# Rescheduling of the last PV group, the max transpose behind it, and the three evacuations of the transposed activations from the two shared PSUM banks

A Trainium2 kernel in raw Bass, reviewed for correctness before it was run.

## The reference

~~~python
import numpy as np
import jax
import jax.numpy as jnp
def _softmax(x, axis=-1):
    return jax.nn.softmax(x, axis=axis)
def _gelu(x):
    return jax.nn.gelu(x, approximate=True)
def _silu(x):
    return jax.nn.silu(x)
def _sigmoid(x):
    return jax.nn.sigmoid(x)
def _layernorm(x, axis=-1, eps=1e-05):
    m = jnp.mean(x, axis=axis, keepdims=True)
    v = jnp.var(x, axis=axis, keepdims=True)
    return (x - m) / jnp.sqrt(v + eps)
def _scatter_add(tgt, idx, src, axis=0):
    return tgt.at[idx].add(src)
def _segment_sum(src, seg, n):
    return jax.ops.segment_sum(src, seg, n)
kernel_name = 'mk_prb_d1_jaxref_r4_aef46f'
def setup_inputs(seed: int=0):
    np.random.seed(seed)
    _w = jnp.asarray
    def _L0_attn_setup():
        import jax, jax.numpy as jnp
        import numpy as np
        import math
        D_MODEL = 256
        N_HEADS = 16
        BASE = 2500
        B, T = (8, 256)
        def hope_bias(pos_independent, T, d_model, n_heads, base):
            dim = d_model // 2
            pos = np.arange(dim, dtype=np.float64)
            freqs_np = 1.0 / base ** (pos / dim)
            active = int(np.sum(freqs_np * 2 * math.pi * T >= 1.0))
            active = min(active, dim - d_model // 4)
            freqs = jnp.asarray(freqs_np[:active], dtype=jnp.float32)
            d = jnp.arange(-(T - 1), T, dtype=jnp.float32)
            theta = d[:, None] * freqs[None, :]
            pv_high = jnp.cos(theta) + jnp.sin(theta)
            latter = dim - active
            pv_const = pos_independent[:latter].sum(axis=-1)
            pv = jnp.concatenate([pv_high, jnp.broadcast_to(pv_const[None, :], (2 * T - 1, latter))], axis=1)
            pairs_per_head = dim // n_heads
            per_head = pv.reshape(2 * T - 1, n_heads, pairs_per_head).sum(axis=-1)
            idx = jnp.arange(T)[:, None] - jnp.arange(T)[None, :] + (T - 1)
            return per_head[idx]
        key = jax.random.key(seed)
        ks = jax.random.split(key, 6)
        d = D_MODEL
        return {'x': jax.random.normal(ks[0], (B, T, d), dtype=jnp.float32), 'w_qkv': jax.random.normal(ks[1], (3 * d, d), dtype=jnp.float32) * 0.02, 'b_qkv': jnp.zeros((3 * d,), dtype=jnp.float32), 'w_proj': jax.random.normal(ks[2], (d, d), dtype=jnp.float32) * 0.02, 'b_proj': jnp.zeros((d,), dtype=jnp.float32), 'pos_independent': jax.random.normal(ks[3], (d // 4, 2), dtype=jnp.float32)}
    _L0_attn_in = _L0_attn_setup()
    def _L0_ffn_setup():
        import jax, jax.numpy as jnp
        import numpy as np
        FEATURES = 256
        D_IN = 256
        def fp8_gemm_optimized(x, input_scale, kernel, kernel_scale):
            s_in = input_scale[0]
            s_k = kernel_scale[0]
            x_q = (x.astype(jnp.float32) / s_in).astype(jnp.float8_e4m3fn)
            k_q = (kernel.astype(jnp.float32) / s_k).astype(jnp.float8_e4m3fn)
            y = jnp.dot(x_q.astype(jnp.float32), k_q.astype(jnp.float32), preferred_element_type=jnp.float32)
            return y * (s_in * s_k)
        key = jax.random.key(seed)
        kx, kk, kb = jax.random.split(key, 3)
        x = jax.random.normal(kx, (4, 2048, D_IN), dtype=jnp.float32)
        limit = np.sqrt(6.0 / (D_IN + FEATURES)).astype(np.float32)
        kernel = jax.random.uniform(kk, (D_IN, FEATURES), dtype=jnp.float32, minval=-limit, maxval=limit).astype(jnp.bfloat16)
        input_scale = jnp.ones((1,), dtype=jnp.float32)
        kernel_scale = jnp.ones((1,), dtype=jnp.float32)
        bias = jnp.zeros((FEATURES,), dtype=jnp.bfloat16)
        return {'x': x, 'kernel': kernel, 'input_scale': input_scale, 'kernel_scale': kernel_scale, 'bias': bias}
    _L0_ffn_in = _L0_ffn_setup()
    _d = {'L0_attn_x': _L0_attn_in['x'], 'L0_attn_w_qkv': _L0_attn_in['w_qkv'], 'L0_attn_b_qkv': _L0_attn_in['b_qkv'], 'L0_attn_w_proj': _L0_attn_in['w_proj'], 'L0_attn_b_proj': _L0_attn_in['b_proj'], 'L0_attn_pos_independent': _L0_attn_in['pos_independent'], 'L0_ffn_kernel': _L0_ffn_in['kernel'], 'L0_ffn_input_scale': _L0_ffn_in['input_scale'], 'L0_ffn_kernel_scale': _L0_ffn_in['kernel_scale'], 'L0_ffn_bias': _L0_ffn_in['bias']}
    _x0 = _d['L0_attn_x']
    _d['L0_attn_x'] = jax.random.normal(jax.random.fold_in(jax.random.key(seed), 1), (16, 512, 256), dtype=_x0.dtype)
    del _x0
    return _d
def reference(L0_attn_x, L0_attn_w_qkv, L0_attn_b_qkv, L0_attn_w_proj, L0_attn_b_proj, L0_attn_pos_independent, L0_ffn_kernel, L0_ffn_input_scale, L0_ffn_kernel_scale, L0_ffn_bias):
    def _L0_attn_ref(x, w_qkv, b_qkv, w_proj, b_proj, pos_independent):
        import jax, jax.numpy as jnp
        import numpy as np
        import math
        D_MODEL = 256
        N_HEADS = 16
        BASE = 2500
        B, T = (8, 256)
        def hope_bias(pos_independent, T, d_model, n_heads, base):
            dim = d_model // 2
            pos = np.arange(dim, dtype=np.float64)
            freqs_np = 1.0 / base ** (pos / dim)
            active = int(np.sum(freqs_np * 2 * math.pi * T >= 1.0))
            active = min(active, dim - d_model // 4)
            freqs = jnp.asarray(freqs_np[:active], dtype=jnp.float32)
            d = jnp.arange(-(T - 1), T, dtype=jnp.float32)
            theta = d[:, None] * freqs[None, :]
            pv_high = jnp.cos(theta) + jnp.sin(theta)
            latter = dim - active
            pv_const = pos_independent[:latter].sum(axis=-1)
            pv = jnp.concatenate([pv_high, jnp.broadcast_to(pv_const[None, :], (2 * T - 1, latter))], axis=1)
            pairs_per_head = dim // n_heads
            per_head = pv.reshape(2 * T - 1, n_heads, pairs_per_head).sum(axis=-1)
            idx = jnp.arange(T)[:, None] - jnp.arange(T)[None, :] + (T - 1)
            return per_head[idx]
        Bm, Tm, C = x.shape
        H = N_HEADS
        hd = C // H
        qkv = x @ w_qkv.T + b_qkv
        qkv = qkv.reshape(Bm, Tm, 3, H, hd).transpose(2, 0, 3, 1, 4)
        q, k, v = (qkv[0], qkv[1], qkv[2])
        att = jnp.einsum('bhqd,bhkd->bhqk', q, k) / jnp.sqrt(jnp.float32(hd))
        bias = hope_bias(pos_independent, Tm, C, H, BASE)
        att = att + bias.transpose(2, 0, 1)[None]
        causal = jnp.tril(jnp.ones((Tm, Tm), dtype=bool))
        att = jnp.where(causal[None, None], att, -jnp.inf)
        att = jax.nn.softmax(att, axis=-1)
        out = jnp.einsum('bhqk,bhkd->bhqd', att, v)
        out = out.transpose(0, 2, 1, 3).reshape(Bm, Tm, C)
        return out @ w_proj.T + b_proj
    def _L0_ffn_ref(x, kernel, input_scale, kernel_scale, bias):
        import jax, jax.numpy as jnp
        import numpy as np
        FEATURES = 256
        D_IN = 256
        def fp8_gemm_optimized(x, input_scale, kernel, kernel_scale):
            s_in = input_scale[0]
            s_k = kernel_scale[0]
            x_q = (x.astype(jnp.float32) / s_in).astype(jnp.float8_e4m3fn)
            k_q = (kernel.astype(jnp.float32) / s_k).astype(jnp.float8_e4m3fn)
            y = jnp.dot(x_q.astype(jnp.float32), k_q.astype(jnp.float32), preferred_element_type=jnp.float32)
            return y * (s_in * s_k)
        dtype = jnp.bfloat16
        x = x.astype(dtype)
        orig_shape = x.shape
        x2 = x.reshape(-1, x.shape[-1])
        y = fp8_gemm_optimized(x2, input_scale, kernel, kernel_scale)
        y = y.astype(dtype) + bias
        return y.reshape(orig_shape[:-1] + (FEATURES,))
    x = L0_attn_x
    xn = _layernorm(x, axis=-1)
    x = x + _L0_attn_ref(xn, L0_attn_w_qkv, L0_attn_b_qkv, L0_attn_w_proj, L0_attn_b_proj, L0_attn_pos_independent) + _L0_ffn_ref(xn, L0_ffn_kernel, L0_ffn_input_scale, L0_ffn_kernel_scale, L0_ffn_bias)
    return x
_drawn_inputs = setup_inputs
def setup_inputs(seed=0):
    import zlib
    import numpy as np
    out = dict(_drawn_inputs(seed))
    spreads = {'L0_attn_b_qkv': (0.0, 0.37), 'L0_attn_b_proj': (0.0, 0.1)}
    factors = {'L0_attn_pos_independent': 8.0}
    for name, (base, spread) in spreads.items():
        noise = np.random.default_rng([zlib.crc32(name.encode()), seed]).standard_normal(out[name].shape)
        drawn = base * np.exp(spread * noise) if base else spread * noise
        out[name] = jnp.asarray(drawn.astype(out[name].dtype))
    for name, factor in factors.items():
        out[name] = (out[name] * factor).astype(out[name].dtype)
    return out
~~~

## The kernel before

This version passed the check below.

Parts that the change does not touch are left out, as marked.

~~~python
import itertools
from contextlib import ExitStack
import numpy as np
import concourse.bass as bass
from concourse import mybir
P = 128
B, T, C = 16, 512, 256
H, HD = 16, 16
TT = T // P
CT = C // P
G = 4
HU = H // G
BASE = 2500
EPS = 1e-5
PAIRS = H // 2
ROWS = 4
SLOTS = 12
CHUNKS = 12
ROW = G * SLOTS
WJ = [T - P * j for j in range(TT)]
LAST_SLOT = [3, 7, 11]
QUERY_TILES = [(3,)] * 4 + [(2,)] * 4 + [(1, 0)] * 4
PV_AT = [(1, 0), (2, 3), (3, 3), (0, 3)]
PV_REST_AT = {0: (1, 3)}
MT_AT, FIRST_MT_AT = [(0, 3), (1, 3), (2, 3), (3, 3)], (0, 5)
QK_AT = [(0, 6), (0, 9), (1, 6), (1, 9)]
V_AT = [(2, 6), (2, 9)]
FF_AT = [(2, 0), (2, 0)]
PJ_AT = [(3, 0), (3, 6)]
T_AT, FIRST_T_AT = (3, 9), (0, 1)
OUT_AT = 4
FIRST_MT_OUT_AT = (0, 6)
MAX_AT, FIRST_MAX_AT = 2, (0, 4)
QK_HI_AT, QK_LO_AT = [(0, 6), (0, 9), (1, 6), (1, 9)], [(0, 7), (0, 10), (1, 7), (1, 10)]
V_OUT_AT = [(2, 6), (2, 9)]
AH_AT = [(2, 2), (2, 3)]
FF_OUT_AT = [(2, 0), (2, 1)]
RESULT_AT = [(3, 1), (3, 6)]
NORM_AT = [(3, 1), (3, 3), (3, 4), (3, 6)]
XH_AT, FIRST_XH_AT = [(3, 9), (3, 10)], [(0, 2), (0, 2)]
XL_AT, FIRST_XL_AT = [(3, 10), (0, 0)], [(0, 3), (0, 3)]
INVERT_AT, LAST_INVERT_AT = (0, 8), (3, 8)
STATS_AT, AGGR_AT = [(1, 3), (1, 3), (1, 6), (1, 6)], (1, 7)
MAGIC_AT = [(2, 3), (2, 6), (2, 9)]
EARLY = 4
FIRST_UNIT = [[(1 + n // CHUNKS, n % CHUNKS) for n in range(EARLY + a, EARLY + e)]
              for a, e in [(2 * k, 2 * k + 2) for k in range(8)] + [(16 + k, 17 + k) for k in range(4)]]
FIRST_CHUNKS = [0, 1, 4, 5, 8, 9, 2, 3, 6, 7, 10, 11]
KINDS = ("PV", "MT", "QK", "V", "FF", "PJ", "T")
ORDER = [(KINDS[kind], i) for _, kind, i in sorted((at, kind, i) for kind, ats in enumerate(
    (PV_AT, MT_AT, QK_AT, V_AT, FF_AT, PJ_AT, [T_AT, T_AT])) for i, at in enumerate(ats))]
assert len(ORDER) % 2 == 0
MISC_BANK = {job: n % 2 for n, job in enumerate(ORDER)}
MASKED = -1.0e30
LEAST = -3.0e38
Q_HI, K_HI = slice(0, 2), slice(0, 3, 2)
Q_LO, K_LO = 2, 1
E4_LEAST = 2.0 ** -6
E4_MAGIC = 1.5 * 2.0 ** 20
E4_OVER = float(np.finfo(np.float32).max / np.float32(464.0))
F32 = mybir.dt.float32
F32R = mybir.dt.float32r
BF16 = mybir.dt.bfloat16
I32 = mybir.dt.int32
ALU = mybir.AluOpType
ACT = mybir.ActivationFunctionType
AX_X = mybir.AxisListType.X
AX_XY = mybir.AxisListType.XY
def due(jobs, g, k, lag=0):
    return [i for i, (jg, jk) in enumerate(jobs) if SLOTS * jg + jk == SLOTS * g + k - lag]
def position_tables():
    dim = C // 2
    freqs = (1.0 / BASE ** (np.arange(dim, dtype=np.float64) / dim))[: dim - C // 4].astype(np.float32)
    angle = np.arange(T, dtype=np.float64)[None, :] * freqs.astype(np.float64)[:, None]
    c, s = np.cos(angle).reshape(8, 8, T), np.sin(angle).reshape(8, 8, T)
    q = np.concatenate([c, s], axis=1).reshape(P, T)
    k = np.concatenate([c - s, c + s], axis=1).reshape(P, T)
    return [a.reshape(4, 32, T).swapaxes(0, 1).reshape(P, T).astype(np.float32) for a in (q, k)]
def build(nc, x, w_qkv, b_qkv, w_proj, b_proj, pos, ffn_w, s_in, s_k, ffn_b, feat_q, feat_k, out):
    with ExitStack() as ctx:
        def sb(name, shape, dt):
            return ctx.enter_context(nc.sbuf_tensor(name, shape, dt))
        def ps(name, shape):
            return ctx.enter_context(nc.psum_tensor(name, shape, F32))
        def sem(name):
            return ctx.enter_context(nc.semaphore(name))
        STK = sb("stacks", [P, PAIRS, 2, T], F32R)
        EXT = sb("low_features", [P, PAIRS // 2, 2, T], F32R)
        PROBS = sb("probs", [P, HU * (T + sum(WJ))], F32)
        X = sb("x_ring", [P, 4, TT, C], F32)
        XN = sb("xn", [P, TT, C], F32)
        XH = sb("xnT_hi", [P, CT, T], F32R)
        XL = sb("xnT_lo", [P, CT, T], F32R)
        QKP = sb("qk_parts", [P, 2, ROWS, 2, T], F32R)
        VA = sb("v_ones", [P, TT, H, HD, 2], F32)
        VS = sb("v_rows", [P, TT, C], F32)
        OT = sb("out_T", [P, T], F32)
        AS = sb("attn", [P, 2, CT, T], F32)
        DEN = sb("denominators", [P, T // 8], F32)
        RDEN = sb("denominators_inv", [P, T // 8], F32)
        AH = sb("attn_hi", [P, CT, T], F32R)
        AL = sb("attn_lo", [P, CT, T], F32R)
        XB = sb("xnT_bf16", [P, CT, T], BF16)
        QZ = sb("quant_work", [P, 2, CT, T], F32)
        QT, QM = QZ[:, 0], QZ[:, 1]
        QE = XN[:, :, :].rearrange("p t c -> p (t c)").rearrange("p (a n) -> p a n", n=T)
        XQ = sb("xq", [P, CT, T], BF16)
        Y1 = XB[:, :, :].rearrange("p a n -> p (a n)").rearrange("p (t c) -> p t c", c=C)
        MX = sb("row_max", [P, 2, 72], F32)
        MTS = sb("neg_max_T", [HU * 2 * TT, 2, P], F32R)
        ST6 = sb("bn_six", [P, TT, 6], F32)
        MV = sb("mean_var", [P, TT, 2], F32)
        VE = sb("var_eps", [P, TT], F32)
        RSTD = sb("rstd", [P, TT], F32)
        NH = sb("neg_half", [P, TT], F32)
        NM = sb("neg_mean", [P, TT], F32)
        NMR = sb("neg_mean_rstd", [P, TT], F32)
        WH = sb("w_qkvT_hi", [P, CT, 3 * C], F32R)
        WL = sb("w_qkvT_lo", [P, CT, 3 * C], F32R)
        PH = sb("w_projT_hi", [P, CT, C], F32R)
        PL = sb("w_projT_lo", [P, CT, C], F32R)
        KQ = sb("ffn_w_q", [P, CT, C], BF16)
        IDF = sb("ident_f32", [P, P], F32)
        NID = sb("neg_ident_f32", [P, P], F32)
        CMQ = sb("causal_mask_q", [P, T], BF16)
        BQ = sb("b_qkv", [P, 6], F32)
        BP = sb("b_proj", [P, C], F32)
        BF = sb("b_ffn", [P, C], BF16)
        SC = sb("ffn_scales", [P, 5], F32)
        POS = sb("pos_col", [P, 1], F32)
        HEAD = sb("same_head", [P, P], F32)
        ROWC = sb("rows_of_head", [P, 4], F32)
        CSUM = sb("const_bias", [P, 2], F32)
        CPART = sb("const_bias_parts", [P, 5, 2], F32)
        CLO = sb("const_bias_hi", [P, 2], F32R)
        RB = QE
# ... lines 137 to 143 left out
        SB_ = [ps(f"score_{i}", [P, 512]) for i in "abc"]
        STB = [ps(f"scoreT_{i}", [P, 512]) for i in "abc"]
        MBS = [ps("misc_a", [P, 512]), ps("misc_b", [P, 512])]
# ... lines 147 to 180 left out
        t_ready = sem("xnT_in_psum")
        xb_ready = sem("xnT_bf16_written")
        xh_ready = sem("xnT_hi_written")
        xl_ready = sem("xnT_lo_written")
        qk_ready = sem("qk_in_psum")
        qh_ready = sem("qk_hi_written")
        ql_ready = sem("qk_lo_written")
        stack_loaded = [sem(f"stack{g}_loaded") for g in range(G)]
        max_loaded = [sem(f"max{g}_in_stack") for g in range(G)]
# ... lines 190 to 240 left out
        def qk_part(m, part):
            at = ((Q_HI, Q_LO), (K_HI, K_LO))[m % 2][part]
            return QKP[:, m // 2, at, m % 2, :]
        def misc_of(kind, i):
            return MBS[MISC_BANK[kind, i]]
        def probs_slot(g, k):
# ... lines 247 to 270 left out
        recips = nc.dram_tensor("recips", (H, T), F32, kind="Internal").ap()
        def attn_row(b):
            return AS[:, bass.ds(b % 2, 1), :, :].rearrange("p o a n -> p (o a) n")
        def x_slot(b):
            return X[:, bass.ds(b % 4, 1), :, :].rearrange("p o t c -> p (o t) c")
        block = ctx.enter_context(nc.Block())
        @block.sync
        def _(sp):
# ... lines 279 to 285 left out
            def load_max(b, g):
                sp.wait_ge(mts_ready, 4 * b + g + 1)
                send_max(sp, g)
            def regroup(b, g, early):
                if g == 0 and not early:
                    wait_alone(sp, (w_loaded, 16), (al_ready, b), (rc_ready, b), (ot_ready, 4 * b + g + 1))
                else:
                    sp.wait_ge(ot_ready, 4 * b + g + 1)
                send_attn(sp, b, g)
            def store_recips(b):
# ... lines 296 to 343 left out
            load_low_features(0)
            sp.wait_ge(ql_ready, 2)
            for u, loaded in enumerate((first_pair, stack_loaded[0])):
                sp.dma_start(STK[:, u, :, :].bitcast(F32), QKP[pair_rows(u), 0, :, :, :].bitcast(F32)).then_inc(loaded, 16)
            load_stack(0, 1)
            sp.wait_ge(ql_ready, 4)
            sp.wait_ge(const_made, 2)
            load_stack(0, 2)
            load_low_features(1)
            def store_out(b):
                sp.wait_ge(out_ready, 2 * (b + 1))
                sp.dma_start(out[bass.ds(b - 1, 1), :, :].rearrange("o (t p) c -> p (o t) c", p=P),
                             x_slot(b + 3)).then_inc(out_stored, 16)
            def body(b, first, last, load):
# ... lines 358 to 371 left out
                if not last:
                    wait_alone(sp, (w_loaded, 16), (st_ready, ROW * b + SLOTS),
                               (ql_ready, 4 * (b + 1) + 2))
                    load_stack(b + 1, 0)
                load_max(b, 2)
# ... lines 377 to 382 left out
                if not last:
                    wait_alone(sp, (w_loaded, 16), (st_ready, ROW * b + 3 * SLOTS),
                               (ql_ready, 4 * (b + 1) + 4))
                    load_stack(b + 1, 2)
                if not last:
                    load_max(b + 1, 0)
                regroup(b, 2, first)
                if not first and not last:
                    store_out(b)
            body(0, True, False, True)
            with sp.Fori(1, B - 2) as b:
                body(b, False, False, True)
            body(B - 2, False, False, False)
            body(B - 1, False, True, False)
            store_recips_of(0, 12, B)
            spread_recips_of(0, 12, B, rb_loaded)
            store_recips_of(12, 16, B + 1)
            spread_recips_of(12, 16, B + 1, rb_last)
            store_out(B - 1)
            for i in range(2):
                sp.wait_ge(out_ready, 2 * B + 2 * i + 2)
                sp.dma_start(out[B - 1:B, 2 * P * i:2 * P * i + 2 * P, :].rearrange("o (t p) c -> p (o t) c", p=P),
                             x_slot(B - 1)[:, 2 * i:2 * i + 2, :]).then_inc(out_stored, 16)
            sp.wait_ge(out_stored, 16 * (B + 2))
        @block.tensor
        def _(pe):
            mm = nc.tensor.matmul
            bank_read = [None, None]
            def done(kind, i, b):
                return {"V": (vs_ready, 2 * b + i + 3), "T": (xl_ready, 2 * b + i + 5),
                        "QK": (ql_ready, 4 * b + i + 5), "FF": (y1_ready, 2 * b + i + 1),
                        "PV": (ot_ready, 4 * b + (i + 1) % G), "PJ": (out_ready, 2 * b + i + 1), "MT": (mts_ready, 4 * b + i + 2)}[kind]
            def misc(kind, i, b):
                n = MISC_BANK[kind, i]
                if bank_read[n]:
                    pe.wait_ge(*bank_read[n])
                bank_read[n] = done(kind, i, b)
                return MBS[n]
            def split3(o, a, b_, n):
                (ah, al), (bh, bl) = a, b_
                for ct in range(CT):
                    for i, (l, r) in enumerate(((ah, bh), (ah, bl), (al, bh))):
                        last = mm(o, l(ct), r(ct), start=(ct == 0 and i == 0), stop=(ct == CT - 1 and i == 2))
                return last
            def job_T(b, ct):
                if ct == 0:
                    pe.wait_ge(xn_ready, TT * (b + 1))
                bank = misc("T", ct, b - 2)
                for t in range(TT):
                    last = nc.tensor.transpose(bank[:, P * t:P * t + P], XN[:, t, P * ct:P * ct + P], IDF[:, :])
                last.then_inc(t_ready, 1)
            def job_QK(b, m):
                col = P * [0, 2, 1, 3][m]
                if m == 0:
                    pe.wait_ge(xl_ready, 2 * (b + 1))
                bank = misc("QK", m, b - 1)
                split3(bank[:, :], (lambda ct: WH[:, ct, col:col + P], lambda ct: WL[:, ct, col:col + P]),
                       (lambda ct: XH[:, ct, :], lambda ct: XL[:, ct, :]), T).then_inc(qk_ready, 1)
            def by_tokens(bank, i, ah, al, bh, bl):
                for t in (2 * i, 2 * i + 1):
                    o = bank[:, C * (t % 2):C * (t % 2) + C]
                    last = split3(o, (lambda ct: ah[:, ct, P * t:P * t + P], lambda ct: al[:, ct, P * t:P * t + P]),
                                  (bh, bl), C)
                return last
            def job_V(b, i):
                by_tokens(misc("V", i, b - 1), i, XH, XL, lambda ct: WH[:, ct, 2 * C:3 * C], lambda ct: WL[:, ct, 2 * C:3 * C]) \
                    .then_inc(v_ready, 1)
            def job_PJ(b, i):
                if i == 0:
                    pe.wait_ge(al_ready, b + 2)
                by_tokens(misc("PJ", i, b + 1), i, AH, AL, lambda ct: PH[:, ct, :], lambda ct: PL[:, ct, :]).then_inc(pj_ready, 1)
            def job_FF(b, i):
                if i == 0:
                    pe.wait_ge(xq_ready, b + 1)
                    pe.wait_ge(kq_made, 1)
                bank = misc("FF", i, b)
                for t in (2 * i, 2 * i + 1):
                    for ct in range(CT):
                        last = mm(bank[:, C * (t % 2):C * (t % 2) + C], XQ[:, ct, P * t:P * t + P], KQ[:, ct, :],
                                  start=(ct == 0), stop=(ct == CT - 1))
                last.then_inc(ff_ready, 1)
            def job_MT(b, g):
                pe.wait_ge(mh_done, 4 * b + g + 1)
                bank = misc("MT", (g - 1) % G, b if g else b - 1)
                for part, ident in enumerate((IDF, NID)):
                    last = mm(bank[0:HU * 2 * TT, 0:P], MX[:, g % 2, 32 * part:32 * part + 32], ident[:, :],
                              start=(part == 0), stop=(part == 1))
                last.then_inc(mt_ready, 1)
            def scores(b, g, c, n=None):
                early = n is not None
                n = CHUNKS * g + c if n is None else n
                rows, u = rows_of(HU * g + (c % 4 ^ 1))
                if c == 0 and not early:
# ... lines 476 to 487 left out
            def scores_T(b, g, k, first):
# ... lines 489 to 494 left out
                if n >= 3 or not first:
                    pe.wait_ge(exp_done, ROW * b + n - 2)
                tiles = [k // 4] if k < 8 else [2, 3]
                o = 0
                for j in tiles:
                    bank = STB[n % 3][:, o:o + WJ[j]]
                    o += WJ[j]
                    last = mm(bank, STK[rows, u, 1, P * j:P * j + P], STK[rows, u, 0, P * j:T], start=True, stop=(g >= 2))
                    if g < 2:
                        yield
                        last = mm(bank, EXT[rows, u, 1, P * j:P * j + P], EXT[rows, u, 0, P * j:T],
                                  start=False, stop=True)
                    if j == tiles[-1]:
                        last.then_inc(st_ready, 1)
                    yield
            def in_turn(*streams):
                streams = list(streams)
                while streams:
                    streams = [x for x in streams if next(x, streams) is not streams]
            def pv(b, g, tiles, then):
                if 0 in tiles:
                    if g == 0:
                        pe.wait_ge(va_ready, b + 1)
                    misc("PV", g, b if g < 3 else b + 1)
                elif then:
                    job_MT(*then)
                bank = misc_of("PV", g)
                for j in tiles:
                    pe.wait_ge(mask_done, 12 * b + 3 * g + min(j, 2) + 1)
                    for i in range(HU):
                        last = mm(bank[32 * i:32 * i + 32, P * j:T],
                                  VA[:, j, HU * g + i, :, :].rearrange("p d a -> p (d a)"),
                                  probs(g, j)[:, i, :], start=(j == 0), stop=(j == TT - 1))
                    if j == 0 and then:
                        job_MT(*then)
                if TT - 1 in tiles:
                    last.then_inc(pv_done, 1)
            pe.sem_inc(pj_ready, 2)
            def warm(n, bank):
                for _ in range(n):
                    mm(bank[:, :], CMQ[:, 0:P], CMQ[:, :], start=True, stop=True)
            pe.wait_ge(ident_steps, 5)
            warm(8, SB_[0])
            pe.wait_ge(w_loaded, 16)
            for ct in range(CT):
                for m in range(4):
                    last = nc.tensor.transpose(by_pairs(SB_[ct][:, P * m:P * m + P]), w_raw[:, m, P * ct:P * ct + P], IDF[:, :])
                last.then_inc(setup_T, 1)
            pe.wait_ge(head_made, 3)
            pe.wait_ge(feat_raw, 48)
            mm(STB[1][:, 0:2], HEAD[:, :], POS[:, 0:1].broadcast_to([P, 2]), start=True, stop=True).then_inc(csum_ready, 1)
            warm(4, STB[2])
            for ct in range(CT):
                job_T(0, ct)
            warm(3, STB[2])
            pe.wait_ge(setup_lo, 2)
            for m in range(2):
                pe.wait_ge(xb_ready, m + 1)
                job_QK(0, m)
            pe.wait_ge(wv_loaded, 16)
# ... lines 555 to 581 left out
            pe.wait_ge(ident_steps, 8)
            job_MT(0, 0)
            for c in range(EARLY):
                in_turn(scores(0, 1, c))
            pe.wait_ge(consts_made, 4)
            pe.wait_ge(bp_made, 1)
            def body(b, first, last, more):
                if not first and not last:
                    for n in range(2):
                        job = [x for x in ORDER if MISC_BANK[x] == n][-1]
                        bank_read[n] = done(*job, b - 1)
                for g in range(G):
                    nb, ng = (b, g + 2) if g < 2 else (b + 1, g - 2)
                    ahead = not (last and g >= 2)
                    for k in range(SLOTS):
                        pb, pg = (b, g - 1) if g else (b - 1, 3)
                        if first and g == 0:
                            in_turn(scores_T(b, g, k, first), itertools.chain(*(scores(b, i, c) for i, c in FIRST_UNIT[k])))
                        elif ahead:
                            in_turn(scores_T(b, g, k, first), scores(nb, ng, k))
                        else:
                            in_turn(scores_T(b, g, k, first))
                        if not (first and g == 0):
                            then = None if last and g == 3 else (b, g + 1) if g < 3 else (b + 1, 0)
                            if (g, k) == PV_AT[pg]:
                                pv(pb, pg, range(1) if pg in PV_REST_AT else range(TT), None if pg in PV_REST_AT else then)
                            if pg in PV_REST_AT and (g, k) == PV_REST_AT[pg]:
                                pv(pb, pg, range(1, TT), then)
                        if first and (g, k) == FIRST_MT_AT:
                            job_MT(b, 1)
                        if (g, k) == FIRST_T_AT and first:
                            for i in range(CT):
# ... lines 614 to 631 left out
            body(B - 1, False, True, False)
            pv(B - 1, 3, range(TT), None)
            banks = [STB[0], STB[1], SB_[0], SB_[1]]
            pe.wait_ge(exp_done, ROW * B)
# ... lines 636 to 650 left out
        def _(act):
            A = nc.scalar.activation
# ... lines 653 to 659 left out
            def V_evac(b, i):
                act.wait_ge(v_ready, 2 * b + i + 1)
                if i == 0 and not (isinstance(b, int) and b == 0):
                    act.wait_ge(va_ready, b)
                A(VS[:, 2 * i:2 * i + 2, :], misc_of("V", i)[:, :].rearrange("p (t c) -> p t c", c=C), ACT.Copy).then_inc(vs_ready, 1)
            def XH_evac(b, ct):
                act.wait_ge(t_ready, 2 * b + ct + 1)
                A(XH[:, ct, :], misc_of("T", ct)[:, :], ACT.Copy).then_inc(xh_ready, 1)
            def XB_evac(b, ct):
                A(XB[:, ct, :], misc_of("T", ct)[:, :], ACT.Copy).then_inc(xb_ready, 1)
            def QK_evac(b, m, first):
                act.wait_ge(qk_ready, 4 * b + m + 1)
# ... lines 672 to 674 left out
                bias = [0, 2, 1, 3][m]
                A(qk_part(m, 0), misc_of("QK", m)[:, :].unsqueeze(1).broadcast_to([P, 2, T]), ACT.Identity, bias=BQ[:, bias:bias + 1]).then_inc(qh_ready, 1)
            def max_hi(b, g):
                act.wait_ge(max_done, ROW * b + CHUNKS * (g + 1))
# ... lines 679 to 682 left out
            def max_T(b, g):
                act.wait_ge(mt_ready, 4 * b + g + 1)
                A(MTS[:, g % 2, :], misc_of("MT", (g - 1) % G)[0:HU * 2 * TT, 0:P], ACT.Copy, scale=-1.0).then_inc(mts_ready, 1)
            def normalise(b, t):
                if t == 0:
# ... lines 688 to 704 left out
            for ct in range(CT):
                XH_evac(0, ct)
                XB_evac(0, ct)
            act.wait_ge(bq_scaled, 1)
            for m in (0, 1):
# ... lines 710 to 720 left out
            max_T(0, 0)
            act.wait_ge(mts_ready, 1)
            send_max(act, 0)
            act.wait_ge(setup_step, 3)
            for t in range(TT):
                normalise(1, t)
            def out_T(b, g, skip_wait):
                act.wait_ge(pv_done, 4 * b + g + 1)
                if not skip_wait:
                    before = (g - 1) % 2, 16 * (2 * b + (g + 1) // 2)
                    act.wait_ge(ot_stored[before[0]], before[1])
                    act.wait_ge(den_loaded[before[0]], before[1])
                A(OT[:, :], misc_of("PV", g)[:, :], ACT.Copy).then_inc(ot_ready, 1)
                if g == 3 and isinstance(b, int) and b == B - 1:
                    act.wait_ge(ot_ready, 4 * B)
                    send_attn(act, b, 3)
            def attn_hi(b, ct):
                if ct == 0:
                    act.wait_ge(div_done, b + 1)
                    act.wait_ge(pj_ready, 2 * (b + 1))
                A(AH[:, ct, :], attn_row(b)[:, ct, :], ACT.Copy).then_inc(ah_ready, 1)
            def body(b, first, last, more):
                for g in range(G):
                    for k in range(SLOTS):
                        pb, pg = (b, g - 1) if g else (b - 1, 3)
                        if (g, k) == FIRST_MAX_AT if first and g == 0 else k == MAX_AT:
                            if not (last and g == 3):
                                max_hi(*((b, g + 1) if g < 3 else (b + 1, 0)))
                        if k == OUT_AT and not (first and g == 0):
                            if not (last and g == 3):
                                max_T(*((b, g + 1) if g < 3 else (b + 1, 0)))
                            out_T(pb, pg, first and pg == 0)
                        act.wait_ge(st_ready, ROW * b + SLOTS * g + k + 1)
                        if first and (g, k) == (0, 4):
                            for i in range(2):
                                act.wait_ge(feat_loaded[i], 64)
                        w = WJ[k // 4] if k < 8 else WJ[2] + WJ[3]
                        A(probs_slot(g, k), STB[(SLOTS * g + k) % 3][:, 0:w], ACT.Exp).then_inc(exp_done, 1)
                        if first and (g, k) == FIRST_MT_OUT_AT:
                            max_T(b, 1)
                        if not last:
                            for i in due(FIRST_XH_AT if first else [], g, k):
                                XH_evac(1, i)
                                XB_evac(1, i)
                            for i in due(QK_HI_AT, g, k):
                                QK_evac(b + 1, i, False)
                            for i in due(V_OUT_AT, g, k):
                                V_evac(b + 1, i)
                        if more:
                            for t in due(NORM_AT, g, k):
                                normalise(b + 2, t)
                            for i in due(XH_AT, g, k):
                                XH_evac(b + 2, i)
                                if i == 0:
                                    act.wait_ge(xy_ready, b + 1)
                                XB_evac(b + 2, i)
                        if not first:
                            for ct in due(AH_AT, g, k):
                                attn_hi(b - 1, ct)
                        for i in due(FF_OUT_AT, g, k):
                            act.wait_ge(ff_ready, 2 * b + i + 1)
                            if i == 0 and not last:
                                act.wait_ge(qz_done, b + 2)
                            A(Y1[:, 2 * i:2 * i + 2, :], misc_of("FF", i)[:, :].rearrange("p (t c) -> p t c", c=C),
                              ACT.Identity, scale=SC[:, 3:4]).then_inc(y1_ready, 1)
            body(0, True, False, True)
            with act.Fori(1, B - 2) as b:
                body(b, False, False, True)
            body(B - 2, False, False, False)
            body(B - 1, False, True, False)
            out_T(B - 1, 3, False)
            for ct in range(CT):
                act.wait_ge(div_done, B + ct)
                act.wait_ge(pj_ready, 2 * B)
                A(AH[:, ct, :], attn_row(B - 1)[:, ct, :], ACT.Copy).then_inc(ah_ready, 1)
        @block.vector
        def _(dve):
            V = nc.vector
            def stats(b, t):
                if t == 0:
                    dve.wait_ge(x_loaded, 16 * (b + 1))
                V.bn_stats(ST6[:, t, :], x_slot(b)[:, t, :]).then_inc(bn_done, 1)
            def aggregate(b):
                if not (isinstance(b, int) and b == 0):
                    dve.wait_ge(ve_done, b)
                    dve.wait_ge(nm_done, b)
                for t in range(TT):
                    wait_alone(dve, (x_loaded, 16), (bn_done, 4 * b + t + 1))
                    V.bn_aggr(MV[:, t, :], ST6[:, t, :]).then_inc(mv_done, 1)
            def T_lo(b, ct):
                dve.wait_ge(xb_ready, 2 * b + ct + 1)
                V.tensor_tensor(XL[:, ct, :], misc_of("T", ct)[:, :], XH[:, ct, :].bitcast(F32), ALU.subtract) \
                    .then_inc(xl_ready, 1)
            def QK_lo(b, m):
                bias = [0, 2, 1, 3][m]
                dve.wait_ge(qh_ready, 4 * b + m + 1)
                V.scalar_tensor_tensor(out=qk_part(m, 1), in0=misc_of("QK", m)[:, :], scalar=BQ[:, bias:bias + 1],
                                       in1=qk_part(m, 0)[:, 0, :].bitcast(F32), op0=ALU.add, op1=ALU.subtract) \
                    .then_inc(ql_ready, 1)
            def chunk_max(b, g, c, n=None):
                n, h, o = CHUNKS * g + c if n is None else n, c % 4 ^ 1, 0
                wait_alone(dve, (x_loaded, 16), (s_ready, ROW * b + n + 1))
                for qt in QUERY_TILES[c]:
                    w = P * (qt + 1)
                    bank = SB_[n % 3][:, o:o + w]
                    o += w
                    last = V.tensor_tensor_reduce(bank, bank, CMQ[:, T - w:T], 1.0, LEAST, ALU.add, ALU.max,
                                                  MX[:, g % 2, 8 * h + 4 + qt:8 * h + 5 + qt])
                last.then_inc(max_done, 1)
            def invert(b):
                for i in range(2):
                    dve.wait_ge(den_loaded[i], 32 * (b + 1))
                V.reciprocal(RDEN[:, :], DEN[:, :]).then_inc(rc_ready, 1)
            def result(b, i):
                dve.wait_ge(pj_ready, 2 * b + i + 3)
                dve.wait_ge(xy_ready, b + 1)
                xs = x_slot(b + 4)[:, 2 * i:2 * i + 2, :]
                V.tensor_tensor(xs, misc_of("PJ", i)[:, :].rearrange("p (t c) -> p t c", c=C), xs, ALU.add) \
                    .then_inc(out_ready, 1)
            def quant_magic(b, part):
                if part == 0:
                    if isinstance(b, int) and b < 2:
                        dve.wait_ge(qk_magic, b + 1)
                    else:
                        wait_alone(dve, (x_loaded, 16), (qk_magic, b + 1), (div_done, b - 1))
                    V.tensor_scalar(QE.bitcast(I32), QT.bitcast(I32), 0x7F800000, None, ALU.bitwise_and) \
                        .then_inc(qe_done, 1)
                else:
# ... lines 849 to 852 left out
            step = [0]
            def then(ins):
                step[0] += 1
                ins.then_inc(setup_step, 1)
                dve.wait_ge(setup_step, step[0])
            dve.sem_inc(out_ready, 2)
            dve.wait_ge(ident_steps, 3)
            V.tensor_reduce(ROWC[:, :], IDF[:, :].rearrange("p (a d j) -> p d a j", d=HD, j=4)[:, 0:4, :, :], AX_XY, ALU.add) \
# ... lines 861 to 882 left out
            dve.wait_ge(small_loaded, 16 * 7)
            then(V.reciprocal(SC[:, 4:5], SC[:, 1:2]))
            then(V.reciprocal(SC[:, 2:3], SC[:, 0:1]))
            then(V.tensor_tensor(SC[:, 3:4], SC[:, 0:1], SC[:, 1:2], ALU.mult))
            QK_lo(0, 1)
            dve.wait_ge(setup_hi, 3)
# ... lines 889 to 895 left out
            dve.wait_ge(kq_step, 3)
            V.tensor_scalar(ke.bitcast(I32), kt.bitcast(I32), 0x7F800000, None, ALU.bitwise_and).then_inc(kq_step, 1)
            dve.wait_ge(kq_step, 4)
            V.scalar_tensor_tensor(out=km, in0=ke, scalar=E4_LEAST, in1=km, op0=ALU.max, op1=ALU.mult) \
# ... lines 900 to 914 left out
            def body(b, first, last, more):
                for g in range(G):
                    nb, ng = (b, g + 2) if g < 2 else (b + 1, g - 2)
                    ahead = not (last and g >= 2)
                    for k in range(SLOTS):
                        if first and g == 0:
                            for i, c in FIRST_UNIT[k]:
                                chunk_max(b, i, c)
                        elif ahead:
                            chunk_max(nb, ng, k)
                        if not last:
                            for i in due(FIRST_XL_AT if first and g == 0 else XL_AT, g, k):
                                if g < 3 or more:
                                    T_lo(b + 1 if g < 3 else b + 2, i)
# ... lines 929 to 955 left out
            for ct in range(CT):
# ... lines 957 to 963 left out
                V.tensor_tensor(AL[:, ct, :], at[:, ct, :], AH[:, ct, :].bitcast(F32), ALU.subtract).then_inc(al_ready, 1)
            dve.wait_ge(xy_ready, B)
            for t in range(TT):
                dve.wait_ge(pj_ready, 2 * B + t + 1)
                xs = x_slot(B - 1)[:, t, :]
                V.tensor_tensor(xs, [STB[0], STB[1], SB_[0], SB_[1]][t][:, 0:C], xs, ALU.add).then_inc(out_ready, 1)
        @block.gpsimd
        def _(pool):
            GP = nc.gpsimd
# ... lines 973 to 984 left out
            def quant_scale(b):
                if isinstance(b, int) and b == 0:
                    pool.wait_ge(xb_ready, 2)
                else:
                    wait_alone(pool, (ident_steps, 3), (xb_ready, 2 * (b + 1)), (xq_ready, b))
                GP.tensor_scalar(QT, XB[:, :, :], SC[:, 2:3], 1.0, ALU.mult, ALU.mult).then_inc(qt_done, 1)
                GP.tensor_scalar(QM, XB[:, :, :], SC[:, 2:3], E4_OVER, ALU.mult, ALU.mult).then_inc(qz_done, 1)
# ... lines 992 to 1007 left out
            def ffn_bias(b):
                pool.wait_ge(y1_ready, 2 * (b + 1))
                GP.tensor_tensor(Y1[:, :, :], Y1[:, :, :], BF[:, :].unsqueeze(1).broadcast_to([P, TT, C]),
                                 ALU.add).then_inc(y2_ready, 1)
            def add_ffn(b):
                pool.wait_ge(y2_ready, b + 1)
                pool.wait_ge(xp_ready, b + 1)
                xs = x_slot(b + 4)
                GP.tensor_tensor(xs, xs, Y1[:, :, :], ALU.add).then_inc(xy_ready, 1)
            def add_bias(b):
                pool.wait_ge(xn_ready, TT * (b + 1))
# ... lines 1019 to 1022 left out
            def v_beside_ones(b, first):
                if first:
                    pool.wait_ge(vs_ready, 2)
                else:
                    wait_alone(pool, (ident_steps, 3), (vs_ready, 2 * (b + 1)), (pv_done, 4 * b))
                GP.tensor_scalar(VA[:, :, :, :, 0].rearrange("p t h d -> p (t h d)"), VS[:, :, :].rearrange("p t c -> p (t c)"),
                                 1.0, 0.0, ALU.mult, ALU.add).then_inc(va_ready, 1)
# ... lines 1030 to 1125 left out
_INS = ["L0_attn_x", "L0_attn_w_qkv", "L0_attn_b_qkv", "L0_attn_w_proj", "L0_attn_b_proj",
        "L0_attn_pos_independent", "L0_ffn_kernel", "L0_ffn_input_scale", "L0_ffn_kernel_scale", "L0_ffn_bias"]
def kernel(**inputs):
# ... lines 1129 to 1134 left out
    def give(name, a):
        arrays[name] = a
        args.append(nc.dram_tensor(name, a.shape, _mybir.dt.from_np(a.dtype), kind="ExternalInput").ap())
# ... lines 1138 to 1141 left out
    args.append(nc.dram_tensor("out", (B, T, C), F32, kind="ExternalOutput").ap())
# ... lines 1143 to 1146 left out
~~~

## The change

The change starts the PV product of head group 3 three slots earlier. Key tile 0 runs at slot (0, 0) of the next batch, and the remaining tiles plus the max transpose run at (0, 3). To free the shared banks in time, the bf16 copy of the transposed activations is separated from the high-part copy and spread over slots (3, 10) and (0, 2). The low-part subtraction now needs only the high part, so it no longer waits for the bf16 copy. The tensor engine waits for both the low-part and the bf16 readers before it reuses a bank.

~~~diff
--- before.py
+++ after.py
@@ -19,10 +19,10 @@
 ROW = G * SLOTS
 WJ = [T - P * j for j in range(TT)]
 LAST_SLOT = [3, 7, 11]
 QUERY_TILES = [(3,)] * 4 + [(2,)] * 4 + [(1, 0)] * 4
-PV_AT = [(1, 0), (2, 3), (3, 3), (0, 3)]
-PV_REST_AT = {0: (1, 3)}
+PV_AT = [(1, 0), (2, 3), (3, 3), (0, 0)]
+PV_REST_AT = {0: (1, 3), 3: (0, 3)}
 MT_AT, FIRST_MT_AT = [(0, 3), (1, 3), (2, 3), (3, 3)], (0, 5)
 QK_AT = [(0, 6), (0, 9), (1, 6), (1, 9)]
 V_AT = [(2, 6), (2, 9)]
 FF_AT = [(2, 0), (2, 0)]
@@ -37,9 +37,10 @@
 FF_OUT_AT = [(2, 0), (2, 1)]
 RESULT_AT = [(3, 1), (3, 6)]
 NORM_AT = [(3, 1), (3, 3), (3, 4), (3, 6)]
 XH_AT, FIRST_XH_AT = [(3, 9), (3, 10)], [(0, 2), (0, 2)]
-XL_AT, FIRST_XL_AT = [(3, 10), (0, 0)], [(0, 3), (0, 3)]
+XB_AT = [(3, 10), (0, 2)]
+XL_AT, FIRST_XL_AT = [(3, 9), (0, 3)], [(0, 3), (0, 3)]
 INVERT_AT, LAST_INVERT_AT = (0, 8), (3, 8)
 STATS_AT, AGGR_AT = [(1, 3), (1, 3), (1, 6), (1, 6)], (1, 7)
 MAGIC_AT = [(2, 3), (2, 6), (2, 9)]
 EARLY = 4
@@ -406,17 +407,18 @@
             sp.wait_ge(out_stored, 16 * (B + 2))
         @block.tensor
         def _(pe):
             mm = nc.tensor.matmul
-            bank_read = [None, None]
+            bank_read = [[], []]
             def done(kind, i, b):
-                return {"V": (vs_ready, 2 * b + i + 3), "T": (xl_ready, 2 * b + i + 5),
-                        "QK": (ql_ready, 4 * b + i + 5), "FF": (y1_ready, 2 * b + i + 1),
-                        "PV": (ot_ready, 4 * b + (i + 1) % G), "PJ": (out_ready, 2 * b + i + 1), "MT": (mts_ready, 4 * b + i + 2)}[kind]
+                return {"V": [(vs_ready, 2 * b + i + 3)], "T": [(xl_ready, 2 * b + i + 5), (xb_ready, 2 * b + i + 5)],
+                        "QK": [(ql_ready, 4 * b + i + 5)], "FF": [(y1_ready, 2 * b + i + 1)],
+                        "PV": [(ot_ready, 4 * b + (i + 1) % G)], "PJ": [(out_ready, 2 * b + i + 1)],
+                        "MT": [(mts_ready, 4 * b + i + 2)]}[kind]
             def misc(kind, i, b):
                 n = MISC_BANK[kind, i]
-                if bank_read[n]:
-                    pe.wait_ge(*bank_read[n])
+                for read in bank_read[n]:
+                    pe.wait_ge(*read)
                 bank_read[n] = done(kind, i, b)
                 return MBS[n]
             def split3(o, a, b_, n):
                 (ah, al), (bh, bl) = a, b_
@@ -515,9 +517,9 @@
                 if 0 in tiles:
                     if g == 0:
                         pe.wait_ge(va_ready, b + 1)
                     misc("PV", g, b if g < 3 else b + 1)
-                elif then:
+                elif then and g < 3:
                     job_MT(*then)
                 bank = misc_of("PV", g)
                 for j in tiles:
                     pe.wait_ge(mask_done, 12 * b + 3 * g + min(j, 2) + 1)
@@ -528,8 +530,10 @@
                     if j == 0 and then:
                         job_MT(*then)
                 if TT - 1 in tiles:
                     last.then_inc(pv_done, 1)
+                if 0 not in tiles and then and g == 3:
+                    job_MT(*then)
             pe.sem_inc(pj_ready, 2)
             def warm(n, bank):
                 for _ in range(n):
                     mm(bank[:, :], CMQ[:, 0:P], CMQ[:, :], start=True, stop=True)
@@ -746,11 +750,14 @@
                         if (g, k) == FIRST_MAX_AT if first and g == 0 else k == MAX_AT:
                             if not (last and g == 3):
                                 max_hi(*((b, g + 1) if g < 3 else (b + 1, 0)))
                         if k == OUT_AT and not (first and g == 0):
+                            if g == 0:
+                                out_T(pb, pg, False)
                             if not (last and g == 3):
                                 max_T(*((b, g + 1) if g < 3 else (b + 1, 0)))
-                            out_T(pb, pg, first and pg == 0)
+                            if g > 0:
+                                out_T(pb, pg, first and pg == 0)
                         act.wait_ge(st_ready, ROW * b + SLOTS * g + k + 1)
                         if first and (g, k) == (0, 4):
                             for i in range(2):
                                 act.wait_ge(feat_loaded[i], 64)
@@ -761,8 +768,10 @@
                         if not last:
                             for i in due(FIRST_XH_AT if first else [], g, k):
                                 XH_evac(1, i)
                                 XB_evac(1, i)
+                            if (g, k) == XB_AT[1] and not first:
+                                XB_evac(b + 1, 1)
                             for i in due(QK_HI_AT, g, k):
                                 QK_evac(b + 1, i, False)
                             for i in due(V_OUT_AT, g, k):
                                 V_evac(b + 1, i)
@@ -770,11 +779,11 @@
                             for t in due(NORM_AT, g, k):
                                 normalise(b + 2, t)
                             for i in due(XH_AT, g, k):
                                 XH_evac(b + 2, i)
-                                if i == 0:
-                                    act.wait_ge(xy_ready, b + 1)
-                                XB_evac(b + 2, i)
+                            if (g, k) == XB_AT[0]:
+                                act.wait_ge(xy_ready, b + 1)
+                                XB_evac(b + 2, 0)
                         if not first:
                             for ct in due(AH_AT, g, k):
                                 attn_hi(b - 1, ct)
                         for i in due(FF_OUT_AT, g, k):
@@ -807,9 +816,9 @@
                 for t in range(TT):
                     wait_alone(dve, (x_loaded, 16), (bn_done, 4 * b + t + 1))
                     V.bn_aggr(MV[:, t, :], ST6[:, t, :]).then_inc(mv_done, 1)
             def T_lo(b, ct):
-                dve.wait_ge(xb_ready, 2 * b + ct + 1)
+                dve.wait_ge(xh_ready, 2 * b + ct + 1)
                 V.tensor_tensor(XL[:, ct, :], misc_of("T", ct)[:, :], XH[:, ct, :].bitcast(F32), ALU.subtract) \
                     .then_inc(xl_ready, 1)
             def QK_lo(b, m):
                 bias = [0, 2, 1, 3][m]
~~~

## The check

The check is the build for the chip, then a run in the instruction-level simulator with its race detector on. The run must end, and the outputs must be finite and agree with the reference within bounds. The ways it can end:

A. it passes
B. a data race: two accesses to the same memory (SBUF, PSUM or DRAM) that nothing orders, a PSUM bank conflict among them
C. a semaphore race: a wait that different increments can meet, or an increment or clear that is not ordered with a wait and can change what the wait sees
D. deadlock or hang: instructions wait on each other for ever, whether the build finds the cycle, the simulator stops, or the run times out
E. NaN or inf turns up in an output or on the way
F. wrong values: finite, but they differ from the reference by more than the check allows
G. a read of memory that was never written or still holds another tile's data, or an access out of bounds
H. the build refuses the kernel: no space, an operand or instruction that the hardware rules do not allow, or a check of the builder such as low-precision accumulation
I. the chip stops the program with an error

## The review, before the run

**Bank assignment.** `ORDER` still has 20 jobs. PV3 moves from (0,3) to (0,0) but stays first, with MT0 second. PV3, QK0 and T0 stay in bank 0; MT0, QK1 and T1 stay in bank 1. No other job falls between PV3's two halves in bank 0, so its accumulation group stays intact.

**Bank release to PE.** `done("T")` now lists `xl_ready` and `xb_ready`, both at `2 * b + i + 5`. `job_T` passes b-2, giving 2b+ct+1, the count after `T_lo(b,ct)` and `XB_evac(b,ct)`. The loop-entry reset uses b-1, giving 2(b+1)+ct+1, which matches the T(b+1) issued one trip earlier. Safe.

**Counts.**
- `xb_ready`: two in setup, two in body 0 for batch 1. Then each batch gets one at (3,10) and one at (0,2) of the next body. `XB_evac(B-1,1)` falls in body B-2, which is `not last`. Complete and in order.
- `xh_ready` rises in the same order, so `2 * b + ct + 1` is exact.
- `T_lo` runs for batch 1 in body 0, then ct 0 at (3,9) and ct 1 at (0,3). None is lost.

**XB/Y1 alias.** `XB_evac(b+2,0)` waits `xy_ready >= b+1`. The second half follows on the same engine, so `add_ffn(b)` has read all of Y1. `quant_scale` waits for both halves. Safe.

**PROBS.** Exp slot 4 overwrites the single-buffered tiles. `out_T` still waits `pv_done` at `k == OUT_AT`, before that exp. Safe.

**Deadlock.**
- PV3 tile 0 at (0,0) needs XL0 (DVE 3,9), XB0 (ACT 3,10) and the mask for exp (3,3). None needs later PE work.
- MT0 at (0,3) needs XB1 (ACT 0,2) and XL1 (DVE 0,3). DVE's chunk 3 is issued by PE before the PV remainder.
- ACT now runs `out_T` before `max_T` at g = 0, matching the PE order. `out_T(b-1,3)` needs the group-2 regroup, which SP issues earlier.
- The pool's slot for `quant_scale` is not shown. A late `xb_ready` should only delay it.

**Least trusted: ACT and DVE on one T bank.** Previously `T_lo` had `dve.wait_ge(xb_ready, ...)`. DVE read the bank only after both ACT copies had finished. Now it has `dve.wait_ge(xh_ready, ...)`, and `XB_evac` has no wait on `xl_ready`. Both instructions read all 128 partitions and 512 columns of `misc_of("T", ct)`.

- Setup: ACT runs `XH_evac(0, ct)` then `XB_evac(0, ct)` back to back. The first increment of `xh_ready` releases DVE into the bank ACT is about to read again. Each read takes roughly 0.6 µs, so they overlap if DVE is ready.
- Body 0 at (0,2) repeats that pairing for batch 1.
- Steady state, ct 0: `T_lo` follows XH at (3,9) and XB comes at (3,10). ACT's waits there, `st_ready`, `t_ready` and `xy_ready`, do not imply that this `T_lo` has finished.
- Steady state, ct 1: XB is at ACT slot (0,2) and `T_lo` at DVE slot (0,3). Of ACT's work, PE's slot-3 scores wait only for exp of slot 0, so DVE can reach `T_lo` while ACT is still in slot 2.

The slot numbers suggest an order but no semaphore enforces one. No bytes are written, so values stay right. However, the Trainium skill's PSUM page says ScalarE and VectorE reading the same bank and quadrant together is itself a collision, with wrong data returned. The new PE waits protect only the next writer, not these two readers from each other. The other ACT/DVE pair visible on one bank, QK hi/lo, remains serialised by `qh_ready`. The remaining doubt is whether the detector counts two reads.

**Numerics and shapes.** Operands and arithmetic are unchanged. XL still subtracts the completed XH.

Chances: A 0.37, B 0.52, C 0.02, D 0.05, E 0.005, F 0.015, G 0.005, H 0.01, I 0.005.

Forecast: B.

## The result

The version failed with a data race.

~~~text
PsumBankConflict: PSUM bank conflict (core 0): DVE READ(misc_a) and the earlier Activation READ(misc_a) both use PSUM bank 6, partitions 0-31, and nothing orders them: the earlier instruction is Activation instruction #19 and engine DVE is only synchronized with Activation instructions through #18. Two engines may not access one 2048-byte PSUM bank within the same 32-partition quadrant at the same time, reads included and whether or not their bytes overlap (here partitions 0-127 on Activation and 0-127 on DVE): the bank is one single-ported RAM per partition and the hardware does not arbitrate. On trn2 the NEFF runs to completion and NRT reports TRAINIUM_NC_ERROR_TYPE_PSUM_COLLISION (NRT_EXEC_COMPLETED_WITH_ERR, code 1004), a colliding read can return corrupted data and a colliding Activation or DVE write is mostly dropped; measured for every pairing of a PE write, an Activation read or write and a DVE read or write in one block, clean across quadrants and across banks. Order the two with a semaphore wait, or put them on different banks. (neuron-cc's scheduler fences such pairs, in a pass concourse does not run; Tile serializes the accesses to each PSUM bank.)
Prior Instruction I-2631 : ACT Activation out=[dt.bfloat16@xnT_bf16_set:[[1024, 128], [1, 512]]] in=[dt.float32@misc_a_set:[[512, 128], [1, 512]], 0, 1, 0] func=ActivationFunctionType.Copy  update:S[xnT_bf16_written]++1
Current Instruction I-3585 : DVE TensorTensor wait:S[xnT_hi_written]>=1 out=[dt.float32r@xnT_lo_set:[[1024, 128], [1, 512]]] in=[dt.float32@misc_a_set:[[512, 128], [1, 512]], dt.float32@xnT_hi_set:[[1024, 128], [1, 512]]] op=AluOpType.subtract  update:S[xnT_lo_written]++1
~~~

## The repair

A later version passed the same check. Against the failing version:

~~~diff
--- before.py
+++ after.py
@@ -32,20 +32,20 @@
 FIRST_MT_OUT_AT = (0, 6)
 MAX_AT, FIRST_MAX_AT = 2, (0, 4)
 QK_HI_AT, QK_LO_AT = [(0, 6), (0, 9), (1, 6), (1, 9)], [(0, 7), (0, 10), (1, 7), (1, 10)]
 V_OUT_AT = [(2, 6), (2, 9)]
 AH_AT = [(2, 2), (2, 3)]
 FF_OUT_AT = [(2, 0), (2, 1)]
 RESULT_AT = [(3, 1), (3, 6)]
 NORM_AT = [(3, 1), (3, 3), (3, 4), (3, 6)]
 XH_AT, FIRST_XH_AT = [(3, 9), (3, 10)], [(0, 2), (0, 2)]
-XB_AT = [(3, 10), (0, 2)]
-XL_AT, FIRST_XL_AT = [(3, 9), (0, 3)], [(0, 3), (0, 3)]
+XB_AT = [(3, 11), (0, 3)]
+XL_AT, FIRST_XL_AT = [(3, 9), (0, 2)], [(0, 3), (0, 3)]
 INVERT_AT, LAST_INVERT_AT = (0, 8), (3, 8)
 STATS_AT, AGGR_AT = [(1, 3), (1, 3), (1, 6), (1, 6)], (1, 7)
 MAGIC_AT = [(2, 3), (2, 6), (2, 9)]
 EARLY = 4
 FIRST_UNIT = [[(1 + n // CHUNKS, n % CHUNKS) for n in range(EARLY + a, EARLY + e)]
               for a, e in [(2 * k, 2 * k + 2) for k in range(8)] + [(16 + k, 17 + k) for k in range(4)]]
 FIRST_CHUNKS = [0, 1, 4, 5, 8, 9, 2, 3, 6, 7, 10, 11]
 KINDS = ("PV", "MT", "QK", "V", "FF", "PJ", "T")
 ORDER = [(KINDS[kind], i) for _, kind, i in sorted((at, kind, i) for kind, ats in enumerate(
@@ -404,19 +404,19 @@
                 sp.wait_ge(out_ready, 2 * B + 2 * i + 2)
                 sp.dma_start(out[B - 1:B, 2 * P * i:2 * P * i + 2 * P, :].rearrange("o (t p) c -> p (o t) c", p=P),
                              x_slot(B - 1)[:, 2 * i:2 * i + 2, :]).then_inc(out_stored, 16)
             sp.wait_ge(out_stored, 16 * (B + 2))
         @block.tensor
         def _(pe):
             mm = nc.tensor.matmul
             bank_read = [[], []]
             def done(kind, i, b):
-                return {"V": [(vs_ready, 2 * b + i + 3)], "T": [(xl_ready, 2 * b + i + 5), (xb_ready, 2 * b + i + 5)],
+                return {"V": [(vs_ready, 2 * b + i + 3)], "T": [(xb_ready, 2 * b + i + 5)],
                         "QK": [(ql_ready, 4 * b + i + 5)], "FF": [(y1_ready, 2 * b + i + 1)],
                         "PV": [(ot_ready, 4 * b + (i + 1) % G)], "PJ": [(out_ready, 2 * b + i + 1)],
                         "MT": [(mts_ready, 4 * b + i + 2)]}[kind]
             def misc(kind, i, b):
                 n = MISC_BANK[kind, i]
                 for read in bank_read[n]:
                     pe.wait_ge(*read)
                 bank_read[n] = done(kind, i, b)
                 return MBS[n]
@@ -664,18 +664,19 @@
             def V_evac(b, i):
                 act.wait_ge(v_ready, 2 * b + i + 1)
                 if i == 0 and not (isinstance(b, int) and b == 0):
                     act.wait_ge(va_ready, b)
                 A(VS[:, 2 * i:2 * i + 2, :], misc_of("V", i)[:, :].rearrange("p (t c) -> p t c", c=C), ACT.Copy).then_inc(vs_ready, 1)
             def XH_evac(b, ct):
                 act.wait_ge(t_ready, 2 * b + ct + 1)
                 A(XH[:, ct, :], misc_of("T", ct)[:, :], ACT.Copy).then_inc(xh_ready, 1)
             def XB_evac(b, ct):
+                act.wait_ge(xl_ready, 2 * b + ct + 1)
                 A(XB[:, ct, :], misc_of("T", ct)[:, :], ACT.Copy).then_inc(xb_ready, 1)
             def QK_evac(b, m, first):
                 act.wait_ge(qk_ready, 4 * b + m + 1)
                 if not first:
                     for g in ((0, 1) if m < 2 else (2, 3)):
                         act.wait_ge(stack_loaded[g], 32 * b)
                 bias = [0, 2, 1, 3][m]
                 A(qk_part(m, 0), misc_of("QK", m)[:, :].unsqueeze(1).broadcast_to([P, 2, T]), ACT.Identity, bias=BQ[:, bias:bias + 1]).then_inc(qh_ready, 1)
             def max_hi(b, g):
@@ -702,18 +703,19 @@
             A(BQ[:, 0:2], BQ[:, 0:2], ACT.Copy, scale=HD ** -0.5).then_inc(bq_scaled, 1)
             act.wait_ge(nmr_done, 1)
             for t in range(TT):
                 A(XN[:, t, :], x_slot(0)[:, t, :], ACT.Identity, scale=RSTD[:, t:t + 1], bias=NMR[:, t:t + 1]) \
                     .then_inc(xn_ready, 1)
             act.wait_ge(csum_ready, 1)
             A(CSUM[:, :], STB[1][:, 0:2], ACT.Copy).then_inc(csum_copied, 1)
             for ct in range(CT):
                 XH_evac(0, ct)
+            for ct in range(CT):
                 XB_evac(0, ct)
             act.wait_ge(bq_scaled, 1)
             for m in (0, 1):
                 QK_evac(0, m, True)
             act.wait_ge(setup_T, 3)
             A(WH[:, :, 2 * C:3 * C], SB_[2][:, :].rearrange("p (a c) -> p a c", c=C), ACT.Copy).then_inc(setup_hi, 1)
             for ct in range(CT):
                 act.wait_ge(setup_T, 4 + ct)
                 A(PH[:, ct, :], STB[ct][:, 0:C], ACT.Copy).then_inc(setup_hi, 1)
~~~

## Which parts matter

Each of these was run through the same check:

- only the part of the repair at lines 41 to 42 (from `XB_AT = [(3, 10), (0, 2)]`) of the failing version: failed with a data race, as before
- only the part of the repair at lines 413 to 413 (from `return {"V": [(vs_ready, 2 * b + i + 3)], "T": [(xl_ready, 2 * b + i +`) of the failing version: failed with a data race, as before
- only the part of the repair at lines 673 to 673 (from `A(XB[:, ct, :], misc_of("T", ct)[:, :], ACT.Copy).then_inc(xb_ready, 1`) of the failing version: passed the check
- only the part of the repair at lines 711 to 711 (from `XB_evac(0, ct)`) of the failing version: failed with a data race ("PsumBankConflict: PSUM bank conflict (core 0): Activation READ(misc_a) and the earlier DVE READ(misc_a) both use PSUM bank 6, partitions 0-31, and nothing orders them: the earlier instruction is DVE instruction #20 and engine Activation is only synchronized with DVE instructions through #9. Two engines may not access one 2048-byte PSUM bank within the same 32-partition quadrant at the same time, reads included and whether or not their bytes overlap (here partitions 0-127 on DVE and 0-127 on Activation): the bank is one single-ported RAM per partition and")

## Why

**The fault.** Bank T is read three times for each `ct`: twice by ScalarE (`XH_evac`, then `XB_evac`) and once by VectorE (`T_lo`). Before the change, `T_lo` began with `dve.wait_ge(xb_ready, 2 * b + ct + 1)`. ACT issues the high copy before the bf16 copy, so that wait put VectorE's read after both.

The change replaced the wait with `dve.wait_ge(xh_ready, 2 * b + ct + 1)`. That orders `T_lo` after the high copy only. `XB_evac` held no wait of its own, and no other wait shown orders it against `T_lo` in either direction.

**How the message comes about.** The reported DVE instruction carries `wait:S[xnT_hi_written]>=1`. The threshold is `2 * b + ct + 1`, and it equals 1 only for b = 0 and ct = 0, so this is `T_lo(0, 0)` of the setup. Its bank is `misc_a`, the bank of T 0.

In the setup ACT runs this loop:

`for ct in range(CT):` / `XH_evac(0, ct)` / `XB_evac(0, ct)`

The first `xh_ready` increment comes from `XH_evac(0, 0)`, and `XB_evac(0, 0)` follows it directly on ACT. That fits "the earlier instruction is Activation instruction #19 and engine DVE is only synchronized with Activation instructions through #18". The prior instruction writes `xnT_bf16` from `misc_a` over 128 partitions and 512 columns. VectorE reads the same range.

The waits added in `done`, `"T": [(xl_ready, 2 * b + i + 5), (xb_ready, 2 * b + i + 5)]`, hold back only the tensor engine's next write. They do not separate the two readers.

**What removes it.** The repair adds `act.wait_ge(xl_ready, 2 * b + ct + 1)` to `XB_evac`. The order is now high copy, low subtraction, bf16 copy, each step behind a semaphore. Run alone, this line passed the check, and each of the other three parts alone failed. The other three together without it were not run. It is a real ordering on the shared bank and covers every call of `XB_evac`, so it cures the fault.

**What does not.**
- The slot tables `XB_AT` and `XL_AT` alone still failed as before. The setup loop, where the tool stopped, does not use these tables, so this run does not test the later trips. Slot numbers place instructions in each engine's own stream and by themselves order nothing between engines. With the wait in place, in the steady state they put each bf16 copy at a later slot number than its subtraction (for `ct` 0 it already was), which plausibly shortens ACT's stall; no timing is shown.
- Dropping `xl_ready` from `done` alone still failed as before. With the new wait, `xb_ready` implies the matching `xl_ready`, so the entry is redundant.
- Splitting the setup loop alone still failed, with the roles turned round: "Activation READ(misc_a) and the earlier DVE READ(misc_a)", Activation "only synchronized with DVE instructions through #9". Doing both high copies first moves the bf16 read but still does not order it.

The move of PV 3, the reordered `max_T`/`out_T` and the split group stay in the version that passed with the one line. They are not the cause.

**Not settled.** The tool stops at the first pair. By the code shown, the same order is missing for batch 1 in body 0 and in the later trips, but no run reports those separately. Restoring the old `xb_ready` wait in `T_lo` was not run with the new slots.

## On a chip

Harm on the chip is likely whenever the two reads overlap: the Trainium skill's PSUM page measures a ScalarE read against a VectorE read in one bank and quadrant as a collision, with error 1004 and mostly wrong data for the readers. Both reads here cover all partitions of the same bank, and the setup releases VectorE just as ACT goes on to its second read. Whether they meet in a given run depends on timing that nothing shown measures.

## The review in hindsight

The forecast and the named place were both right. The deciding step was to compare the readers of one bank with each other as well as with the next writer: "The new PE waits protect only the next writer, not these two readers from each other." The review also named the setup loop, which is where the tool stopped.

There is one real flaw of reasoning. It wrote "No bytes are written, so values stay right" and in the next sentence cited the PSUM page for wrong data from colliding reads. The first statement does not hold on the chip.

It also left A at 0.37 because "The remaining doubt is whether the detector counts two reads." The PSUM page says plainly that reads against reads are included, and the old code had kept exactly this pair in order. That was reason for more weight on B.

Its deadlock walk and its counts for `xb_ready` and `xh_ready` fit the later run, in which the one added wait was enough to pass.

## What to carry to other kernels

When a wait is moved to an earlier semaphore so that a consumer can start sooner, list everything the old wait ordered, including two reads by different engines of one PSUM bank. ScalarE and VectorE reading the same bank and quadrant need a semaphore between them, even though neither writes. Slot tables and issue order on separate engines give no order by themselves: here the split setup loop failed alone, the moved slots alone left the setup race as it was, and one wait passed. A wait by the next writer on both readers says nothing about the readers themselves.
